# A change to a kernel

A Trainium2 kernel in Tile for eight cores. Each change is traced through the code before it is run; then its result is given, and at the end why.

## The inputs

From the reference program:

~~~python
kernel_name = 'mk_adj_ffn_d1_adj_r2_e1c5f3'
_drawn_inputs = setup_float32
def setup_float32(seed: int=0):
    np.random.seed(seed)
    _w = jnp.asarray
    def _rec_inputs():
        import jax
        import jax.numpy as jnp
        _gk = jax.random.key(0)
        x = -0.0002928 + 1 * jax.random.normal(jax.random.fold_in(_gk, 1), (4096, 256), jnp.float32)
        _w = (1.0 + jnp.arange(4096, dtype=jnp.float32)) ** (-0.5)
        _w = _w / _w.mean()
        _pij = jnp.clip(0.000976562 * _w[:, None] * _w[None, :], 0.0, 1.0)
        _a = jax.random.uniform(jax.random.fold_in(_gk, 2), (4096, 4096)) < _pij
        _a = jnp.logical_or(_a, jnp.eye(4096, dtype=bool))
        _af = _a.astype(jnp.float32)
        _af = _af * jax.random.uniform(jax.random.fold_in(_gk, 3), (4096, 4096), jnp.float32, 0.05, 1)
        adj = _af
        return (x, adj)
    x, adj = _rec_inputs()
    def _L0_gnn_setup():
        import jax, jax.numpy as jnp
        import numpy as np
        N = 4096
        IN_C = 256
        OUT_C = 256
        key = jax.random.key(0)
        k1, k2, k3 = jax.random.split(key, 3)
        x = jax.random.normal(k1, (N, IN_C), dtype=jnp.float32)
        adj = jax.random.uniform(k2, (N, N), dtype=jnp.float32)
        w = jax.random.uniform(k3, (IN_C, OUT_C), dtype=jnp.float32)
        return {'x': x, 'adj': adj, 'w': w}
    _L0_gnn_all = _L0_gnn_setup()
    _L0_gnn_in = {k: v for k, v in _L0_gnn_all.items() if k in ('w',)}
    del _L0_gnn_all
    def _L0_ffn_setup():
        import jax, jax.numpy as jnp
        import numpy as np
        B, S, H, E, K = (8, 2048, 256, 8, 2)
        key = jax.random.key(0)
        ks = jax.random.split(key, 7)
        s_h = 1.0 / np.sqrt(H)
        s_2h = 1.0 / np.sqrt(2 * H)
        return {'x': jax.random.normal(ks[0], (B, S, H), dtype=jnp.float32), 'gate_w': jax.random.uniform(ks[1], (H, E), minval=-s_h, maxval=s_h, dtype=jnp.float32), 'gate_b': jax.random.uniform(ks[2], (E,), minval=-s_h, maxval=s_h, dtype=jnp.float32), 'w1': jax.random.uniform(ks[3], (E, H, 2 * H), minval=-s_h, maxval=s_h, dtype=jnp.float32), 'b1': jax.random.uniform(ks[4], (E, 2 * H), minval=-s_h, maxval=s_h, dtype=jnp.float32), 'w2': jax.random.uniform(ks[5], (E, 2 * H, H), minval=-s_2h, maxval=s_2h, dtype=jnp.float32), 'b2': jax.random.uniform(ks[6], (E, H), minval=-s_2h, maxval=s_2h, dtype=jnp.float32)}
    _L0_ffn_all = _L0_ffn_setup()
    _L0_ffn_in = {k: v for k, v in _L0_ffn_all.items() if k in ('gate_w', 'gate_b', 'w1', 'b1', 'w2', 'b2')}
    del _L0_ffn_all
    return {'x': x, 'adj': adj, 'L0_gnn_w': _L0_gnn_in['w'], 'L0_ffn_gate_w': _L0_ffn_in['gate_w'], 'L0_ffn_gate_b': _L0_ffn_in['gate_b'], 'L0_ffn_w1': _L0_ffn_in['w1'], 'L0_ffn_b1': _L0_ffn_in['b1'], 'L0_ffn_w2': _L0_ffn_in['w2'], 'L0_ffn_b2': _L0_ffn_in['b2']}
def setup_float32(seed=0):
    import zlib
    import numpy as np
    out = dict(_drawn_inputs(seed))
    spreads = {}
    factors = {'L0_ffn_gate_b': 3.717, 'L0_ffn_b1': 8.0, 'L0_ffn_b2': 7.128}
    for name, (base, spread) in spreads.items():
        noise = np.random.default_rng([zlib.crc32(name.encode()), seed]).standard_normal(out[name].shape)
        drawn = base * np.exp(spread * noise) if base else spread * noise
        out[name] = jnp.asarray(drawn.astype(out[name].dtype))
    for name, factor in factors.items():
        out[name] = (out[name] * factor).astype(out[name].dtype)
    return out
def setup_inputs():
    return {k: jnp.asarray(v).astype(jnp.bfloat16) for k, v in setup_float32(0).items()}
~~~

## The kernel

This version passes the check below.

~~~python
from concourse import bass, mybir
from concourse.libnrt import (
    PhysicalAddress,
    get_dma_mask_from_physical,
    logical_to_physical_core_id,
)
from concourse.masks import make_identity
F32 = mybir.dt.float32
BF = mybir.dt.bfloat16
U32 = mybir.dt.uint32
ACT = mybir.ActivationFunctionType
ALU = mybir.AluOpType
AX = mybir.AxisListType
NCORES = 8
P = 128
N = 4096
ROWS = N // NCORES
NT = ROWS // P
C = 256
E = 8
F = 512
NF = F // P
EPS = 1e-5
def input_shard_spec():
    return {"adj": (("core_a", "core_b", "hbm"), None)}
def kernel(tc, ins, outs):
    nc = tc.nc
    x, adj, out = ins["x"], ins["adj"], outs[0]
    groups = [list(range(NCORES))]
    ET = mybir.EngineType
    with (
        tc.sbuf_pool(name="sb", bufs=1) as sb,
        tc.sbuf_pool(name="wk", bufs=2) as wk,
        tc.psum_pool(name="psa", bufs=4) as pa_,
        tc.psum_pool(name="psb", bufs=4) as pb_,
    ):
        nc.scalar.preload_act_table_set("natural_log_exp_and_others")
        HW = ROWS // 2
        TH = NT // 2
        xo = sb.tile([P, NT, C], BF, name="xo")
        identb = sb.tile([P, P], BF, name="identb")
        make_identity(nc, identb[:])
        identf = sb.tile([P, P], F32, name="identf")
        epsc = sb.tile([P, 1], F32, name="epsc")
        nc.vector.memset(epsc[:], EPS)
        CH = 1024
        NCH = N // CH
        nb = CH // P
        a = sb.tile([P, NT, N], BF, name="a")
        xa = sb.tile([P, NCORES, NT, C], BF, name="xa")
        xr = x.rearrange("(r t p) c -> p r t c", t=NT, p=P)
        wg = sb.tile([P, 2, C], BF, name="wg")
        gw = sb.tile([P, 2, E], BF, name="gw")
        gb = sb.tile([1, E], BF, name="gb")
        b1r = sb.tile([E * NF, P], BF, name="b1r")
        b2 = sb.tile([E, C], BF, name="b2")
        w1 = sb.tile([P, E, 2, F], BF, name="w1")
        w2 = sb.tile([P, E, NF, C], BF, name="w2")
        def behind(load, ins_):
            if ins_ is not None:
                tc.add_manual_dep(
                    load.ins, ins_.ins.name,
                    mybir.DependencyInfo(mybir.DependencyClass.Sync, mybir.DependencyReason.DATA),
                    reason="keep the DMA queues short for the exchange",
                )
        def load_a(q, after=None):
            t, c = divmod(q, NCH)
            behind(nc.sync.dma_start(out=a[:, t, c * CH:(c + 1) * CH], in_=adj[t * P:(t + 1) * P, c * CH:(c + 1) * CH]), after)
        def load_x(g, t, after=None):
            behind(nc.sync.dma_start(out=xa[:, 4 * g:4 * g + 4, t, :], in_=xr[:, 4 * g:4 * g + 4, t, :]), after)
        def load_small():
            nc.sync.dma_start(out=wg[:], in_=ins["L0_gnn_w"].rearrange("(k p) c -> p k c", p=P))
            nc.sync.dma_start(out=gw[:], in_=ins["L0_ffn_gate_w"].rearrange("(k p) e -> p k e", p=P))
            nc.sync.dma_start(out=gb[:], in_=ins["L0_ffn_gate_b"].rearrange("(o e) -> o e", o=1))
            nc.sync.dma_start(out=b1r[:], in_=ins["L0_ffn_b1"].rearrange("e (f p) -> (e f) p", p=P))
            nc.sync.dma_start(out=b2[:], in_=ins["L0_ffn_b2"][:, :])
        def load_w(after):
            for g in range(4):
                behind(nc.sync.dma_start(
                    out=w1[:, 2 * g:2 * g + 2, :, :],
                    in_=ins["L0_ffn_w1"][2 * g:2 * g + 2].rearrange("e (k p) f -> p e k f", p=P),
                ), after)
                nc.sync.dma_start(
                    out=w2[:, 2 * g:2 * g + 2, :, :],
                    in_=ins["L0_ffn_w2"][2 * g:2 * g + 2].rearrange("e (k p) c -> p e k c", p=P),
                )
        mv = sb.tile([P, NT, 2], F32, name="mv")
        ve = sb.tile([P, NT], F32, name="ve")
        def stats(hf):
            for t in range(hf * TH, (hf + 1) * TH):
                st = wk.tile([P, 6], F32, name="st")
                nc.vector.bn_stats(out=st[:], in_=xo[:, t, :])
                nc.vector.bn_aggr(out=mv[:, t, :], in_=st[:])
            sl = slice(hf * TH, (hf + 1) * TH)
            nc.vector.tensor_scalar(out=ve[:, sl], in0=mv[:, sl, 1], scalar1=EPS, scalar2=None, op0=ALU.add)
        at = sb.tile([P, N // P, ROWS], BF, name="at")
        degp = sb.tile([P, NT, NCH], F32, name="degp")
        deg = sb.tile([P, NT], F32, name="deg")
        dinv = sb.tile([P, NT], F32, name="dinv")
        sbo = sb.tile([P, 2, 2, TH], F32, name="sbo")
        yo = sb.tile([P, NT, C], BF, name="yo")
        y = sb.tile([P, N // P, C], BF, name="y")
        rvs = [sb.tile([2 * TH * NCORES, P], F32, name=f"rv{hf}") for hf in range(2)]
        sg = sb.tile([P, 2, NCORES, 2 * TH], F32, name="sg")
        pts = {}
        def rowsum(q):
            t, c = divmod(q, NCH)
            junk = wk.tile([P, CH], BF, name="junk")
            nc.vector.tensor_scalar(
                out=junk[:], in0=a[:, t, c * CH:(c + 1) * CH], scalar1=1.0, scalar2=0.0,
                op0=ALU.mult, op1=ALU.add, accum_out=degp[:, t, c:c + 1],
            )
        def flip(q):
            t, c = divmod(q, NCH)
            pts[q] = pa_.tile([P, nb, P], BF, name="pt", tag="A")
            for k in range(nb):
                nc.tensor.transpose(pts[q][:, k, :], a[:, t, c * CH + k * P:c * CH + (k + 1) * P], identb[:])
        def flipped(q):
            t, c = divmod(q, NCH)
            dst = at[:, c * nb:(c + 1) * nb, t * P:(t + 1) * P]
            if q == 7:
                nc.vector.tensor_copy(dst, pts.pop(q)[:])
            else:
                nc.scalar.activation(dst, pts.pop(q)[:], ACT.Copy)
        def scales_a(hf):
            sl = slice(hf * TH, (hf + 1) * TH)
            nc.vector.tensor_reduce(out=deg[:, sl], in_=degp[:, sl, :], axis=AX.X, op=ALU.add)
            q = wk.tile([P, TH], F32, name="q")
            nc.vector.scalar_tensor_tensor(out=q[:], in0=deg[:, sl], scalar=1.0, in1=ve[:, sl], op0=ALU.add, op1=ALU.mult)
            lq = wk.tile([P, TH], F32, name="lq")
            nc.scalar.activation(lq[:], q[:], ACT.Ln)
            nc.scalar.activation(sbo[:, hf, 0, :], lq[:], ACT.Exp, scale=-0.5)
            nc.vector.scalar_tensor_tensor(
                out=sbo[:, hf, 1, :], in0=mv[:, sl, 0], scalar=-1.0, in1=sbo[:, hf, 0, :], op0=ALU.mult, op1=ALU.mult
            )
        def scales_b(cc, hf):
            sbp = pa_.tile([2 * TH, P], F32, name="sbp", tag="A")
            flip_sb = nc.tensor.transpose(sbp[:], sbo[:, hf, :, :].rearrange("p a t -> p (a t)"), identf[:])
            sbt = wk.tile([2 * TH, P], F32, name="sbt")
            nc.vector.tensor_copy(sbt[:], sbp[:])
            inc = cc.remote_dma_broadcast_einops(rvs[hf][:], sbt[:], remote_sem=cc.sems[hf], repeat="R p f -> S (R p) f")
            return inc, flip_sb
        def own(hf):
            sl = slice(hf * TH, (hf + 1) * TH)
            for tt in range(TH):
                t = hf * TH + tt
                nc.gpsimd.tensor_scalar(
                    out=yo[:, t, :], in0=xo[:, t, :], scalar1=sbo[:, hf, 0, tt:tt + 1], scalar2=sbo[:, hf, 1, tt:tt + 1],
                    op0=ALU.mult, op1=ALU.add,
                )
            ld = wk.tile([P, TH], F32, name="ld")
            nc.scalar.activation(ld[:], deg[:, sl], ACT.Ln, bias=1.0)
            nc.scalar.activation(dinv[:, sl], ld[:], ACT.Exp, scale=-0.5)
        def spread(hf):
            sgp = pa_.tile([P, NCORES, 2 * TH], F32, name="sgp", tag="A")
            nc.tensor.transpose(
                sgp[:].rearrange("p r q -> p (r q)"), rvs[hf][:], identf[0:2 * TH * NCORES, 0:2 * TH * NCORES]
            )
            nc.vector.tensor_copy(sg[:, hf, :, :], sgp[:])
        def scaled(hf, tt, r, eng):
            o, i = y[:, r * NT + hf * TH + tt, :], xa[:, r, hf * TH + tt, :]
            sc, bi = sg[:, hf, r, tt:tt + 1], sg[:, hf, r, TH + tt:TH + tt + 1]
            if eng is nc.scalar:
                nc.scalar.activation(o, i, ACT.Identity, scale=sc, bias=bi)
            else:
                eng.tensor_scalar(out=o, in0=i, scalar1=sc, scalar2=bi, op0=ALU.mult, op1=ALU.add)
        ac = [[pb_.tile([P, HW], F32, name=f"ac{half}{k}", tag="B") for k in range(2)] for half in range(2)]
        aggT = sb.tile([P, 2, ROWS], BF, name="aggT")
        JS = [(r, tt) for g in range(2) for tt in range(TH) for r in range(4 * g, 4 * g + 4)]
        def gnn(hf, half, w0, w1_, js):
            for r, tt in js:
                J = r * NT + hf * TH + tt
                for k in range(2):
                    nc.tensor.matmul(
                        ac[half][k][:, w0:w1_], lhsT=y[:, J, k * P:(k + 1) * P],
                        rhs=at[:, J, half * HW + w0:half * HW + w1_],
                        start=(hf == 0 and (r, tt) == JS[0]),
                        stop=(hf == 1 and (r, tt) == JS[-1]),
                    )
        def gnn_own(half):
            for k in range(2):
                for t in range(half * TH, (half + 1) * TH):
                    nc.tensor.matmul(
                        ac[half][k][:, (t - half * TH) * P:(t - half * TH + 1) * P], lhsT=yo[:, t, k * P:(k + 1) * P], rhs=identb[:],
                        start=False, stop=False,
                    )
        def gnn_out(half):
            i0 = half * HW
            nc.vector.tensor_copy(aggT[:, 0, i0:i0 + HW], ac[half][0][:])
            nc.scalar.activation(aggT[:, 1, i0:i0 + HW], ac[half][1][:], ACT.Copy)
        xm1 = sb.tile([P, NT, C], F32, name="xm1")
        h = sb.tile([P, NT, C], F32, name="h")
        acc = sb.tile([P, NT, C], F32, name="acc")
        ob = sb.tile([P, NT, C], BF, name="ob")
        xnT = sb.tile([P, 2, ROWS], BF, name="xnT")
        wt = sb.tile([P, NT, E], F32, name="wt")
        iota8 = sb.tile([P, E], F32, name="iota8")
        ones1 = sb.tile([1, P], BF, name="ones1")
        b1T = sb.tile([P, E * NF], F32, name="b1T")
        gbuf = sb.tile([P, NCORES - 1, NT, C], BF, name="gbuf")
        zs, tmp = {}, {}
        def ep_z(t, pool, tag):
            zs[t] = pool.tile([P, C], F32, name="z", tag=tag)
            for k in range(2):
                nc.tensor.matmul(
                    zs[t][:], lhsT=aggT[:, k, t * P:(t + 1) * P], rhs=wg[:, k, :], start=(k == 0), stop=(k == 1)
                )
            ex = wk.tile([P, C], F32, name="ex")
            nc.scalar.activation(ex[:], zs[t][:], ACT.Exp, scale=dinv[:, t:t + 1])
            m = wk.tile([P, C], F32, name="m")
            nc.vector.scalar_tensor_tensor(
                out=m[:], in0=ex[:], scalar=1.0, in1=xm1[:, t, :], op0=ALU.min, op1=ALU.add
            )
            tmp[t] = m
        def ep_h(t):
            rl = wk.tile([P, C], F32, name="rl")
            nc.scalar.activation(rl[:], zs.pop(t)[:], ACT.Relu, scale=dinv[:, t:t + 1])
            nc.vector.tensor_add(h[:, t, :], tmp.pop(t)[:], rl[:])
            st = wk.tile([P, 6], F32, name="st2")
            nc.vector.bn_stats(out=st[:], in_=h[:, t, :])
            mv2 = wk.tile([P, 2], F32, name="mv2")
            nc.vector.bn_aggr(out=mv2[:], in_=st[:])
            tmp[t] = mv2
        def ep_n(t):
            mv2 = tmp.pop(t)
            rs = wk.tile([P, 1], F32, name="rs")
            nc.scalar.activation(rs[:], mv2[:, 1:2], ACT.Ln, bias=epsc[:])
            rs2 = wk.tile([P, 1], F32, name="rs2")
            nc.scalar.activation(rs2[:], rs[:], ACT.Exp, scale=-0.5)
            xn = wk.tile([P, C], BF, name="xn")
            nc.vector.tensor_scalar(
                out=xn[:], in0=h[:, t, :], scalar1=mv2[:, 0:1], scalar2=rs2[:], op0=ALU.subtract, op1=ALU.mult
            )
            tmp[t] = xn
        def ep_t(t, pool, tag):
            xn = tmp.pop(t)
            px = pool.tile([P, 2, P], BF, name="px", tag=tag)
            for k in range(2):
                nc.tensor.transpose(px[:, k, :], xn[:, k * P:(k + 1) * P], identb[:])
            nc.vector.tensor_copy(xnT[:, :, t * P:(t + 1) * P], px[:])
        def gate_top(ts, pool, tag):
            n = len(ts)
            lg = pool.tile([P, n, E], F32, name="lg", tag=tag)
            for i, t in enumerate(ts):
                for k in range(2):
                    nc.tensor.matmul(
                        lg[:, i, :], lhsT=xnT[:, k, t * P:(t + 1) * P], rhs=gw[:, k, :], start=(k == 0), stop=False
                    )
                nc.tensor.matmul(lg[:, i, :], lhsT=ones1[:], rhs=gb[:], start=False, stop=True)
            ls = wk.tile([P, n, E], F32, name="ls")
            nc.vector.tensor_copy(ls[:], lg[:])
            mx = wk.tile([P, n, E], F32, name="mx")
            ix = wk.tile([P, n, E], U32, name="ix")
            for i in range(n):
                nc.vector.max_with_indices(mx[:, i, :], ix[:, i, :], ls[:, i, :])
            gg = wk.tile([P, 2, n], F32, name="gg")
            dm = wk.tile([P, n], F32, name="dm")
            nc.vector.tensor_sub(dm[:], mx[:, :, 1], mx[:, :, 0])
            e2 = wk.tile([P, n], F32, name="e2")
            nc.scalar.activation(e2[:], dm[:], ACT.Exp)
            ixf = wk.tile([P, 2, n], F32, name="ixf")
            nc.vector.tensor_copy(ixf[:], ix[:, :, 0:2].rearrange("p n j -> p j n"))
            tmp["gate"] = (gg, e2, ixf)
        def gate_w(ts):
            n = len(ts)
            gg, e2, ixf = tmp.pop("gate")
            oh = wk.tile([P, 2, n, E], F32, name="oh")
            nc.vector.tensor_tensor(
                out=oh[:].rearrange("p j n e -> p (j n) e"),
                in0=iota8[:].unsqueeze(1).to_broadcast([P, 2 * n, E]),
                in1=ixf[:].rearrange("p j n -> p (j n)").unsqueeze(2).to_broadcast([P, 2 * n, E]),
                op=ALU.is_equal,
            )
            p1 = wk.tile([P, n], F32, name="p1")
            nc.vector.tensor_scalar(out=p1[:], in0=e2[:], scalar1=1.0, scalar2=None, op0=ALU.add)
            nc.vector.reciprocal(gg[:, 0, :], p1[:])
            nc.vector.tensor_mul(gg[:, 1, :], gg[:, 0, :], e2[:])
            nc.vector.tensor_tensor(
                out=oh[:].rearrange("p j n e -> p (j n) e"), in0=oh[:].rearrange("p j n e -> p (j n) e"),
                in1=gg[:].rearrange("p j n -> p (j n)").unsqueeze(2).to_broadcast([P, 2 * n, E]),
                op=ALU.mult,
            )
            nc.vector.tensor_add(wt[:, ts[0]:ts[0] + n, :], oh[:, 0, :, :], oh[:, 1, :, :])
        def gate_b(ts, pool, tag):
            n = len(ts)
            wp = pool.tile([E, n, P], F32, name="wp", tag=tag)
            for i, t in enumerate(ts):
                nc.tensor.transpose(wp[:, i, :], wt[:, t, :], identf[:])
            wT = wk.tile([E, n, P], BF, name="wT")
            nc.vector.tensor_copy(wT[:], wp[:])
            tmp["wT"] = wT
        def gate_h(ts, base, pool, tag):
            n = len(ts)
            wT = tmp.pop("wT")
            bp = pool.tile([P, n, C], F32, name="bp", tag=tag)
            for i in range(n):
                nc.tensor.matmul(bp[:, i, :], lhsT=wT[:, i, :], rhs=b2[:], start=True, stop=True)
            nc.vector.tensor_add(base[:, ts[0]:ts[0] + n, :], base[:, ts[0]:ts[0] + n, :], bp[:])
        hTs = {}
        def moe_up(ts, e):
            i0, w = ts[0] * P, len(ts) * P
            hT = wk.tile([P, NF, w], BF, name="hT", tag=f"hT{w}")
            hTs[ts[0], e] = hT
            for f in range(NF):
                hp = pa_.tile([P, w], F32, name="hp", tag="A")
                for k in range(2):
                    nc.tensor.matmul(
                        hp[:], lhsT=w1[:, e, k, f * P:(f + 1) * P], rhs=xnT[:, k, i0:i0 + w],
                        start=(k == 0), stop=(k == 1),
                    )
                bias = b1T[:, e * NF + f:e * NF + f + 1]
                if len(ts) == 1 and f == 3:
                    nc.vector.tensor_scalar(out=hT[:, f, :], in0=hp[:], scalar1=bias, scalar2=0.0, op0=ALU.add, op1=ALU.max)
                else:
                    nc.scalar.activation(hT[:, f, :], hp[:], ACT.Relu, bias=bias)
        def moe_down(ts, e):
            hT = hTs.pop((ts[0], e))
            for n, t in enumerate(ts):
                yp = pb_.tile([P, C], F32, name="yp", tag="B")
                for f in range(NF):
                    nc.tensor.matmul(
                        yp[:], lhsT=hT[:, f, n * P:(n + 1) * P], rhs=w2[:, e, f, :],
                        start=(f == 0), stop=(f == NF - 1),
                    )
                src = h if e == 0 else acc
                dst = ob if e == E - 1 else acc
                nc.vector.scalar_tensor_tensor(
                    out=dst[:, t, :], in0=yp[:], scalar=wt[:, t, e:e + 1], in1=src[:, t, :],
                    op0=ALU.mult, op1=ALU.add,
                )
        ORD = {ET.PE, ET.Activation, ET.DVE, ET.Pool, ET.SP}
        with (
            tc.collective(replica_groups=groups, shared_outs=[v[:] for v in rvs], sems=2) as cc,
            tc.manual_schedule(engines=ORD),
        ):
            def load_own(hf):
                nc.sync.dma_start(
                    out=xo[:, hf * TH:(hf + 1) * TH, :],
                    in_=x[bass.ds(pid_s * ROWS + hf * HW, HW), :].rearrange("(t p) c -> p t c", p=P),
                )
            for q in range(4):
                load_a(q)
            pid_s = nc.sync.partition_id()
            load_own(0)
            for q in range(4, 10):
                load_a(q)
            load_x(0, 0)
            load_x(0, 1)
            def warm(n):
                for _ in range(n):
                    nc.tensor.matmul(ac[1][1][:], lhsT=identb[:], rhs=a[:, 0, 0:HW], start=True, stop=True)
            for q in range(4):
                rowsum(q)
                flip(q)
                if q > 0:
                    flipped(q - 1)
                if q == 0:
                    nc.vector.tensor_copy(identf[:], identb[:])
            stats(0)
            for q in (4, 5):
                rowsum(q)
                flip(q)
                flipped(q - 1)
            rowsum(6)
            flip(6)
            rowsum(7)
            flip(7)
            flipped(5)
            scales_a(0)
            flipped(6)
            flip(8)
            inc0, gate0 = scales_b(cc, 0)
            load_x(1, 0, after=gate0)
            load_x(1, 1)
            load_own(1)
            for q in range(10, 16):
                load_a(q)
            for g in range(2):
                for t in range(TH, NT):
                    load_x(g, t)
            load_small()
            flipped(7)
            flipped(8)
            flip(9)
            flipped(9)
            own(0)
            rowsum(8)
            warm(4)
            cc.wait_inc(cc.sems[0], inc0, acquire=[rvs[0][:]])
            spread(0)
            warm(3)
            def first(n0, n1):
                for n in range(n0, n1):
                    r, tt = JS[n]
                    scaled(0, tt, r, nc.gpsimd if n % 3 == 2 else nc.vector)
                    gnn(0, 0, 0, HW, JS[n:n + 1])
            def cross(c):
                gnn(0, 1, 0, HW, [(r, tt) for r in (2 * c, 2 * c + 1) for tt in range(TH)])
            first(0, 8)
            first(8, 12)
            flip(10)
            flipped(10)
            first(12, 16)
            rowsum(9)
            stats(1)
            rowsum(10)
            for q in (11, 12):
                rowsum(q)
                flip(q)
                flipped(q)
            gnn_own(0)
            for q in (13, 14):
                rowsum(q)
                flip(q)
            rowsum(15)
            scales_a(1)
            flipped(13)
            cross(0)
            flipped(14)
            inc1, gate1 = scales_b(cc, 1)
            flip(15)
            flipped(15)
            load_w(gate1)
            own(1)
            cross(1)
            cc.wait_inc(cc.sems[1], inc1, acquire=[rvs[1][:]])
            spread(1)
            cross(2)
            for n, (r, tt) in enumerate(JS):
                scaled(1, tt, r, nc.vector)
            nc.gpsimd.tensor_scalar(out=xm1[:], in0=xo[:], scalar1=-1.0, scalar2=None, op0=ALU.add)
            for e in range(E):
                nc.gpsimd.memset(iota8[:, e:e + 1], float(e))
            nc.gpsimd.memset(ones1[:], 1.0)
            nc.gpsimd.memset(gbuf[:], 0.0)
            gnn(1, 0, 0, HW, JS)
            gnn_out(0)
            gnn_own(1)
            gnn(1, 1, 0, HW, JS[0:1])
            ep_z(0, pa_, "A")
            ep_z(1, pa_, "A")
            cross(3)
            ep_h(0)
            ep_h(1)
            ep_n(0)
            ep_n(1)
            gnn(1, 1, 0, HW, JS[1:13])
            b1p = pa_.tile([P, E * NF], BF, name="b1p", tag="A")
            nc.tensor.transpose(b1p[:], b1r[:], identb[0:E * NF, 0:E * NF])
            ep_t(0, pa_, "A")
            nc.vector.tensor_copy(b1T[:], b1p[:])
            gnn(1, 1, 0, HW, JS[13:16])
            ep_t(1, pa_, "A")
            gnn_out(1)
        outr = out.rearrange("(r t p) c -> p r t c", t=NT, p=P)
        parts = [[0, 1], [2], [3]]
        units = [(ts, e) for ts in parts for e in range(E)]
        B = (pb_, "B")
        side = [
            lambda: ep_z(2, *B),
            lambda: ep_h(2),
            lambda: ep_z(3, *B),
            lambda: ep_n(2),
            lambda: ep_h(3),
            lambda: ep_t(2, *B),
            lambda: ep_n(3),
            lambda: gate_b([0, 1], *B),
            lambda: ep_t(3, *B),
            lambda: gate_h([0, 1], acc, *B),
            lambda: gate_top([2, 3], *B),
            None,
            lambda: gate_w([2, 3]),
            lambda: gate_b([2, 3], *B),
            None,
            lambda: gate_h([2, 3], h, *B),
        ]
        def aside():
            job = side.pop(0) if side else None
            if job:
                job()
        MO = {ET.PE, ET.Activation, ET.DVE}
        NEAR = 4
        def gather(n, t0, t1):
            for arm in tc.SwitchCoreId([ET.Pool], n=128):
                rank = arm.logical % NCORES
                base = arm.logical - rank
                dst_phys = logical_to_physical_core_id(base, arm.node_id_4)
                if rank == 0:
                    cc.wait_entry_barrier(synchronizes=[gbuf[:]])
                    for g, (r0, r1) in enumerate(((1, NEAR), (NEAR, NCORES))):
                        total = 0
                        for r in range(r0, r1):
                            src = logical_to_physical_core_id(base + r, arm.node_id_4)
                            total += bin(get_dma_mask_from_physical(src, dst_phys)).count("1")
                        cc.wait_inc(cc.sems[2 * n + g], total, acquire=[gbuf[:, r0 - 1:r1 - 1, t0:t1, :]])
                else:
                    pa = PhysicalAddress.from_phys(dst_phys, node_id=arm.node_id_4)
                    cc.remote_dma(
                        gbuf[:, rank - 1, t0:t1, :],
                        ob[:, t0:t1, :],
                        remote_sem=cc.sems[2 * n + (rank >= NEAR)],
                        pid=pa.pnc,
                        routing_id=pa.rid,
                        dma_engine_mask=get_dma_mask_from_physical(arm.pa.phys, dst_phys),
                    )
        def store(t0, t1):
            with tc.If(pid_s == 0):
                nc.sync.dma_start(out=outr[:, 0, t0:t1, :], in_=ob[:, t0:t1, :])
                for r0, r1 in ((1, NEAR), (NEAR, NCORES)):
                    for t in range(t0, t1):
                        nc.sync.dma_start(out=outr[:, r0:r1, t, :], in_=gbuf[:, r0 - 1:r1 - 1, t, :])
        with tc.collective(replica_groups=groups, shared_outs=[gbuf[:]], sems=2 * len(parts)) as cc:
            with tc.manual_schedule(engines=MO):
                moe_up(*units[0])
                gate_top([0, 1], *B)
                gate_w([0, 1])
            for n, ts in enumerate(parts):
                with tc.manual_schedule(engines=MO):
                    for e in range(E):
                        u = n * E + e
                        if u + 1 < len(units):
                            moe_up(*units[u + 1])
                        aside()
                        moe_down(*units[u])
                        aside()
                t0, t1 = ts[0], ts[-1] + 1
                gather(n, t0, t1)
                store(t0, t1)
~~~

## The check

Each version is built for the chip and then run in the instruction-level simulator with its race detector on. The run must end, and the outputs must be finite and agree with the reference within bounds. A version can fail by a data race, a semaphore race, a deadlock, NaN or inf, wrong values, a read of memory that it has not written, or a refusal by the build. The simulator fills memory that was never written with NaN and refuses most reads of bytes that still belong to an earlier tile. Tile gives a tile its slot at its first write; tiles of one tag take their slots in the order in which the code first writes them, while other ready work may be reordered; a deadlock over slots is found when the kernel is built.

## Change 1, to the kernel above

~~~diff
--- before.py
+++ after.py
@@ -4,10 +4,11 @@
     get_dma_mask_from_physical,
     logical_to_physical_core_id,
 )
-from concourse.masks import make_identity
+from concourse.masks import make_identity, make_upper_triangular
 F32 = mybir.dt.float32
 BF = mybir.dt.bfloat16
 U32 = mybir.dt.uint32
+I32 = mybir.dt.int32
 ACT = mybir.ActivationFunctionType
 ALU = mybir.AluOpType
 AX = mybir.AxisListType
@@ -21,6 +22,8 @@
 F = 512
 NF = F // P
 EPS = 1e-5
+CAP = 64
+ND = 2
 def input_shard_spec():
     return {"adj": (("core_a", "core_b", "hbm"), None)}
 def kernel(tc, ins, outs):
@@ -53,7 +56,8 @@
         gw = sb.tile([P, 2, E], BF, name="gw")
         gb = sb.tile([1, E], BF, name="gb")
         b1r = sb.tile([E * NF, P], BF, name="b1r")
-        b2 = sb.tile([E, C], BF, name="b2")
+        b2 = sb.tile([P, C], BF, name="b2")
+        nc.gpsimd.memset(b2[:], 0.0)
         w1 = sb.tile([P, E, 2, F], BF, name="w1")
         w2 = sb.tile([P, E, NF, C], BF, name="w2")
         def behind(load, ins_):
@@ -73,7 +77,7 @@
             nc.sync.dma_start(out=gw[:], in_=ins["L0_ffn_gate_w"].rearrange("(k p) e -> p k e", p=P))
             nc.sync.dma_start(out=gb[:], in_=ins["L0_ffn_gate_b"].rearrange("(o e) -> o e", o=1))
             nc.sync.dma_start(out=b1r[:], in_=ins["L0_ffn_b1"].rearrange("e (f p) -> (e f) p", p=P))
-            nc.sync.dma_start(out=b2[:], in_=ins["L0_ffn_b2"][:, :])
+            nc.sync.dma_start(out=b2[0:E, :], in_=ins["L0_ffn_b2"][:, :])
         def load_w(after):
             for g in range(4):
                 behind(nc.sync.dma_start(
@@ -186,7 +190,10 @@
                     )
         def gnn_out(half):
             i0 = half * HW
-            nc.vector.tensor_copy(aggT[:, 0, i0:i0 + HW], ac[half][0][:])
+            if half == 0:
+                nc.vector.tensor_copy(aggT[:, 0, i0:i0 + HW], ac[half][0][:])
+            else:
+                nc.scalar.activation(aggT[:, 0, i0:i0 + HW], ac[half][0][:], ACT.Copy)
             nc.scalar.activation(aggT[:, 1, i0:i0 + HW], ac[half][1][:], ACT.Copy)
         xm1 = sb.tile([P, NT, C], F32, name="xm1")
         h = sb.tile([P, NT, C], F32, name="h")
@@ -195,6 +202,18 @@
         xnT = sb.tile([P, 2, ROWS], BF, name="xnT")
         wt = sb.tile([P, NT, E], F32, name="wt")
         iota8 = sb.tile([P, E], F32, name="iota8")
+        xn = sb.tile([P, NT, C], BF, name="xn")
+        upper = sb.tile([P, P], BF, name="upper")
+        slots = sb.tile([P, CAP], BF, name="slots")
+        HF = N // 2
+        sel = a[:, 0, 0:HF].rearrange("p (t e s) -> p t e s", t=NT, e=E)
+        selw = a[:, 0, HF:N].rearrange("p (t e s) -> p t e s", t=NT, e=E)
+        back = a[:, 1, 0:HF].rearrange("p (g e s) -> p g e s", g=2, e=E)
+        xg = a[:, 2, 0:N].rearrange("p (g k e i s) -> p g k e i s", g=2, k=2, e=E, i=2)
+        ys = a[:, 3, 0:N].rearrange("p (g e c) -> p g e c", g=2, e=E)
+        wT = sb.tile([P, NT, P], BF, name="wT")
+        peak = sb.tile([1, 2], F32, name="peak")
+        over = sb.tile([1, 1], I32, name="over")
         ones1 = sb.tile([1, P], BF, name="ones1")
         b1T = sb.tile([P, E * NF], F32, name="b1T")
         gbuf = sb.tile([P, NCORES - 1, NT, C], BF, name="gbuf")
@@ -227,79 +246,153 @@
             nc.scalar.activation(rs[:], mv2[:, 1:2], ACT.Ln, bias=epsc[:])
             rs2 = wk.tile([P, 1], F32, name="rs2")
             nc.scalar.activation(rs2[:], rs[:], ACT.Exp, scale=-0.5)
-            xn = wk.tile([P, C], BF, name="xn")
             nc.vector.tensor_scalar(
-                out=xn[:], in0=h[:, t, :], scalar1=mv2[:, 0:1], scalar2=rs2[:], op0=ALU.subtract, op1=ALU.mult
-            )
-            tmp[t] = xn
+                out=xn[:, t, :], in0=h[:, t, :], scalar1=mv2[:, 0:1], scalar2=rs2[:], op0=ALU.subtract, op1=ALU.mult
+            )
         def ep_t(t, pool, tag):
-            xn = tmp.pop(t)
             px = pool.tile([P, 2, P], BF, name="px", tag=tag)
             for k in range(2):
-                nc.tensor.transpose(px[:, k, :], xn[:, k * P:(k + 1) * P], identb[:])
+                nc.tensor.transpose(px[:, k, :], xn[:, t, k * P:(k + 1) * P], identb[:])
             nc.vector.tensor_copy(xnT[:, :, t * P:(t + 1) * P], px[:])
-        def gate_top(ts, pool, tag):
-            n = len(ts)
-            lg = pool.tile([P, n, E], F32, name="lg", tag=tag)
-            for i, t in enumerate(ts):
+        def gate_top(p, pool, tag):
+            lg = pool.tile([P, 2, E], F32, name="lg", tag=tag)
+            for i in range(2):
+                t = 2 * p + i
                 for k in range(2):
                     nc.tensor.matmul(
                         lg[:, i, :], lhsT=xnT[:, k, t * P:(t + 1) * P], rhs=gw[:, k, :], start=(k == 0), stop=False
                     )
                 nc.tensor.matmul(lg[:, i, :], lhsT=ones1[:], rhs=gb[:], start=False, stop=True)
-            ls = wk.tile([P, n, E], F32, name="ls")
-            nc.vector.tensor_copy(ls[:], lg[:])
-            mx = wk.tile([P, n, E], F32, name="mx")
-            ix = wk.tile([P, n, E], U32, name="ix")
-            for i in range(n):
-                nc.vector.max_with_indices(mx[:, i, :], ix[:, i, :], ls[:, i, :])
-            gg = wk.tile([P, 2, n], F32, name="gg")
-            dm = wk.tile([P, n], F32, name="dm")
-            nc.vector.tensor_sub(dm[:], mx[:, :, 1], mx[:, :, 0])
-            e2 = wk.tile([P, n], F32, name="e2")
-            nc.scalar.activation(e2[:], dm[:], ACT.Exp)
-            ixf = wk.tile([P, 2, n], F32, name="ixf")
+            mx = wk.tile([P, 2, E], F32, name="mx")
+            ix = wk.tile([P, 2, E], U32, name="ix")
+            for i in range(2):
+                nc.vector.max(mx[:, i, :], lg[:, i, :])
+            for i in range(2):
+                nc.vector.max_index(ix[:, i, :], mx[:, i, :], lg[:, i, :])
+            ixf = wk.tile([P, 2, 2], F32, name="ixf")
             nc.vector.tensor_copy(ixf[:], ix[:, :, 0:2].rearrange("p n j -> p j n"))
-            tmp["gate"] = (gg, e2, ixf)
-        def gate_w(ts):
-            n = len(ts)
-            gg, e2, ixf = tmp.pop("gate")
-            oh = wk.tile([P, 2, n, E], F32, name="oh")
+            oh = wk.tile([P, 2, 2, E], F32, name="oh")
             nc.vector.tensor_tensor(
                 out=oh[:].rearrange("p j n e -> p (j n) e"),
-                in0=iota8[:].unsqueeze(1).to_broadcast([P, 2 * n, E]),
-                in1=ixf[:].rearrange("p j n -> p (j n)").unsqueeze(2).to_broadcast([P, 2 * n, E]),
+                in0=iota8[:].unsqueeze(1).to_broadcast([P, 4, E]),
+                in1=ixf[:].rearrange("p j n -> p (j n)").unsqueeze(2).to_broadcast([P, 4, E]),
                 op=ALU.is_equal,
             )
-            p1 = wk.tile([P, n], F32, name="p1")
+            mk = wk.tile([P, 2, E], BF, name="mk")
+            nc.vector.tensor_add(mk[:], oh[:, 0, :, :], oh[:, 1, :, :])
+            dm = wk.tile([P, 2], F32, name="dm")
+            nc.vector.tensor_sub(dm[:], mx[:, :, 1], mx[:, :, 0])
+            e2 = wk.tile([P, 2], F32, name="e2")
+            nc.scalar.activation(e2[:], dm[:], ACT.Exp)
+            tmp["gate", p] = (e2, oh, mk)
+        def gate_w(p):
+            e2, oh, _ = tmp["gate", p]
+            gg = wk.tile([P, 2, 2], F32, name="gg")
+            p1 = wk.tile([P, 2], F32, name="p1")
             nc.vector.tensor_scalar(out=p1[:], in0=e2[:], scalar1=1.0, scalar2=None, op0=ALU.add)
             nc.vector.reciprocal(gg[:, 0, :], p1[:])
             nc.vector.tensor_mul(gg[:, 1, :], gg[:, 0, :], e2[:])
             nc.vector.tensor_tensor(
                 out=oh[:].rearrange("p j n e -> p (j n) e"), in0=oh[:].rearrange("p j n e -> p (j n) e"),
-                in1=gg[:].rearrange("p j n -> p (j n)").unsqueeze(2).to_broadcast([P, 2 * n, E]),
+                in1=gg[:].rearrange("p j n -> p (j n)").unsqueeze(2).to_broadcast([P, 4, E]),
                 op=ALU.mult,
             )
-            nc.vector.tensor_add(wt[:, ts[0]:ts[0] + n, :], oh[:, 0, :, :], oh[:, 1, :, :])
-        def gate_b(ts, pool, tag):
-            n = len(ts)
-            wp = pool.tile([E, n, P], F32, name="wp", tag=tag)
-            for i, t in enumerate(ts):
-                nc.tensor.transpose(wp[:, i, :], wt[:, t, :], identf[:])
-            wT = wk.tile([E, n, P], BF, name="wT")
-            nc.vector.tensor_copy(wT[:], wp[:])
-            tmp["wT"] = wT
-        def gate_h(ts, base, pool, tag):
-            n = len(ts)
-            wT = tmp.pop("wT")
-            bp = pool.tile([P, n, C], F32, name="bp", tag=tag)
-            for i in range(n):
-                nc.tensor.matmul(bp[:, i, :], lhsT=wT[:, i, :], rhs=b2[:], start=True, stop=True)
-            nc.vector.tensor_add(base[:, ts[0]:ts[0] + n, :], base[:, ts[0]:ts[0] + n, :], bp[:])
+            nc.vector.tensor_add(wt[:, 2 * p:2 * p + 2, :], oh[:, 0, :, :], oh[:, 1, :, :])
+        def gate_b(p, pool, tag):
+            wp = pool.tile([E, 2, P], F32, name="wp", tag=tag)
+            for i in range(2):
+                nc.tensor.transpose(wp[:, i, :], wt[:, 2 * p + i, :], identf[:])
+            nc.vector.tensor_copy(wT[0:E, 2 * p:2 * p + 2, :], wp[:])
+        def rank(p, pool, tag):
+            mk = tmp["gate", p][2]
+            rk = pool.tile([P, 2, 2, E], F32, name="rk", tag=tag)
+            nc.tensor.matmul(rk[:, 0, :, :], lhsT=upper[:], rhs=mk[:], start=True, stop=True)
+            nc.tensor.matmul(rk[0:1, 1, :, :], lhsT=upper[:, P - 1:P], rhs=mk[:], start=True, stop=True)
+            r1 = wk.tile([P, 2, E], BF, name="r1")
+            nc.vector.tensor_tensor(out=r1[:], in0=rk[:, 0, :, :], in1=mk[:], op=ALU.mult)
+            tmp["rank", p] = r1, rk
+        def low(p):
+            return ND if p == 0 else 0
+        def select(p, i):
+            r1, _ = tmp["rank", p]
+            e0 = low(p)
+            nc.vector.tensor_tensor(
+                out=sel[:, 2 * p + i, e0:, :],
+                in0=slots[:].unsqueeze(1).to_broadcast([P, E - e0, CAP]),
+                in1=r1[:, i, e0:].unsqueeze(2).to_broadcast([P, E - e0, CAP]),
+                op=ALU.is_equal,
+            )
+        def count(p):
+            _, rk = tmp["rank", p]
+            nc.vector.tensor_reduce(
+                out=peak[:, p:p + 1], in_=rk[0:1, 1, :, :].rearrange("p n e -> p (n e)"), axis=AX.X, op=ALU.max
+            )
+        def weigh(p, i):
+            e0 = low(p)
+            nc.gpsimd.tensor_tensor(
+                out=selw[:, 2 * p + i, e0:, :], in0=sel[:, 2 * p + i, e0:, :],
+                in1=wt[:, 2 * p + i, e0:].unsqueeze(2).to_broadcast([P, E - e0, CAP]),
+                op=ALU.mult,
+            )
+        def pick(p, i, k, eng, pool, tag):
+            t, e0 = 2 * p + i, low(p)
+            gp = pool.tile([P, E - e0, CAP], F32, name="gp", tag=tag)
+            nc.tensor.matmul(
+                gp[:].rearrange("p e s -> p (e s)"), lhsT=xn[:, t, k * P:(k + 1) * P],
+                rhs=sel[:, t, e0:, :].rearrange("p e s -> p (e s)"), start=True, stop=True,
+            )
+            if eng is nc.scalar:
+                nc.scalar.activation(xg[:, p, k, e0:, i, :], gp[:], ACT.Copy)
+            else:
+                nc.vector.tensor_copy(xg[:, p, k, e0:, i, :], gp[:])
+        def turn(p, pool, tag):
+            e0 = low(p)
+            bk = pool.tile([P, E, P], BF, name="bk", tag=tag)
+            for e in range(e0, E):
+                for i in range(2):
+                    nc.tensor.transpose(bk[i * CAP:(i + 1) * CAP, e, :], selw[:, 2 * p + i, e, :], identb[:])
+            nc.scalar.activation(back[:, p, e0:, :], bk[:, e0:, :], ACT.Copy)
         hTs = {}
-        def moe_up(ts, e):
+        def up(p, e):
+            hT = wk.tile([P, NF, P], BF, name="hT")
+            hTs["s", p, e] = hT
+            for f in range(NF):
+                hp = pa_.tile([P, P], F32, name="hp", tag="A")
+                for k in range(2):
+                    nc.tensor.matmul(
+                        hp[:], lhsT=w1[:, e, k, f * P:(f + 1) * P],
+                        rhs=xg[:, p, k, e, :, :].rearrange("p i s -> p (i s)"),
+                        start=(k == 0), stop=(k == 1),
+                    )
+                bias = b1T[:, e * NF + f:e * NF + f + 1]
+                if p == 1 and f == 3:
+                    nc.vector.tensor_scalar(out=hT[:, f, :], in0=hp[:], scalar1=bias, scalar2=0.0, op0=ALU.add, op1=ALU.max)
+                else:
+                    nc.scalar.activation(hT[:, f, :], hp[:], ACT.Relu, bias=bias)
+        def down(p, e):
+            hT = hTs.pop(("s", p, e))
+            yp = pb_.tile([P, C], F32, name="yp", tag="B")
+            for f in range(NF):
+                nc.tensor.matmul(yp[:], lhsT=hT[:, f, :], rhs=w2[:, e, f, :], start=(f == 0), stop=(f == NF - 1))
+            nc.vector.tensor_copy(ys[:, p, e, :], yp[:])
+        def combine(p, es, bias, dst, src):
+            sums = [pb_.tile([P, C], F32, name=f"sum{i}", tag="B") for i in range(2)]
+            if bias:
+                for i in range(2):
+                    nc.tensor.matmul(sums[i][:], lhsT=wT[:, 2 * p + i, :], rhs=b2[:], start=True, stop=False)
+            for e in es:
+                for i in range(2):
+                    rows = slice(i * CAP, (i + 1) * CAP)
+                    nc.tensor.matmul(
+                        sums[i][:], lhsT=back[rows, p, e, :], rhs=ys[rows, p, e, :],
+                        start=(not bias and e == es[0]), stop=(e == es[-1]),
+                    )
+            for i in range(2):
+                t = 2 * p + i
+                nc.vector.tensor_tensor(out=dst[:, t, :], in0=sums[i][:], in1=src[:, t, :], op=ALU.add)
+        def dense_up(ts, e):
             i0, w = ts[0] * P, len(ts) * P
-            hT = wk.tile([P, NF, w], BF, name="hT", tag=f"hT{w}")
+            hT = wk.tile([P, NF, w], BF, name="hD")
             hTs[ts[0], e] = hT
             for f in range(NF):
                 hp = pa_.tile([P, w], F32, name="hp", tag="A")
@@ -308,12 +401,8 @@
                         hp[:], lhsT=w1[:, e, k, f * P:(f + 1) * P], rhs=xnT[:, k, i0:i0 + w],
                         start=(k == 0), stop=(k == 1),
                     )
-                bias = b1T[:, e * NF + f:e * NF + f + 1]
-                if len(ts) == 1 and f == 3:
-                    nc.vector.tensor_scalar(out=hT[:, f, :], in0=hp[:], scalar1=bias, scalar2=0.0, op0=ALU.add, op1=ALU.max)
-                else:
-                    nc.scalar.activation(hT[:, f, :], hp[:], ACT.Relu, bias=bias)
-        def moe_down(ts, e):
+                nc.scalar.activation(hT[:, f, :], hp[:], ACT.Relu, bias=b1T[:, e * NF + f:e * NF + f + 1])
+        def dense_down(ts, e, dst, src):
             hT = hTs.pop((ts[0], e))
             for n, t in enumerate(ts):
                 yp = pb_.tile([P, C], F32, name="yp", tag="B")
@@ -322,8 +411,6 @@
                         yp[:], lhsT=hT[:, f, n * P:(n + 1) * P], rhs=w2[:, e, f, :],
                         start=(f == 0), stop=(f == NF - 1),
                     )
-                src = h if e == 0 else acc
-                dst = ob if e == E - 1 else acc
                 nc.vector.scalar_tensor_tensor(
                     out=dst[:, t, :], in0=yp[:], scalar=wt[:, t, e:e + 1], in1=src[:, t, :],
                     op0=ALU.mult, op1=ALU.add,
@@ -432,6 +519,9 @@
             for e in range(E):
                 nc.gpsimd.memset(iota8[:, e:e + 1], float(e))
             nc.gpsimd.memset(ones1[:], 1.0)
+            nc.gpsimd.iota(slots[:], pattern=[[1, CAP]], base=1, channel_multiplier=0, allow_small_or_imprecise_dtypes=True)
+            make_upper_triangular(nc, upper[:])
+            nc.gpsimd.memset(wT[:], 0.0)
             nc.gpsimd.memset(gbuf[:], 0.0)
             gnn(1, 0, 0, HW, JS)
             gnn_out(0)
@@ -451,33 +541,12 @@
             nc.vector.tensor_copy(b1T[:], b1p[:])
             gnn(1, 1, 0, HW, JS[13:16])
             ep_t(1, pa_, "A")
+            gate_top(0, pa_, "A")
             gnn_out(1)
         outr = out.rearrange("(r t p) c -> p r t c", t=NT, p=P)
-        parts = [[0, 1], [2], [3]]
-        units = [(ts, e) for ts in parts for e in range(E)]
         B = (pb_, "B")
-        side = [
-            lambda: ep_z(2, *B),
-            lambda: ep_h(2),
-            lambda: ep_z(3, *B),
-            lambda: ep_n(2),
-            lambda: ep_h(3),
-            lambda: ep_t(2, *B),
-            lambda: ep_n(3),
-            lambda: gate_b([0, 1], *B),
-            lambda: ep_t(3, *B),
-            lambda: gate_h([0, 1], acc, *B),
-            lambda: gate_top([2, 3], *B),
-            None,
-            lambda: gate_w([2, 3]),
-            lambda: gate_b([2, 3], *B),
-            None,
-            lambda: gate_h([2, 3], h, *B),
-        ]
-        def aside():
-            job = side.pop(0) if side else None
-            if job:
-                job()
+        A = (pa_, "A")
+        pairs = [[0, 1], [2, 3]]
         MO = {ET.PE, ET.Activation, ET.DVE}
         NEAR = 4
         def gather(n, t0, t1):
@@ -509,20 +578,76 @@
                 for r0, r1 in ((1, NEAR), (NEAR, NCORES)):
                     for t in range(t0, t1):
                         nc.sync.dma_start(out=outr[:, r0:r1, t, :], in_=gbuf[:, r0 - 1:r1 - 1, t, :])
-        with tc.collective(replica_groups=groups, shared_outs=[gbuf[:]], sems=2 * len(parts)) as cc:
+        with tc.collective(replica_groups=groups, shared_outs=[gbuf[:]], sems=2 * len(pairs)) as cc:
             with tc.manual_schedule(engines=MO):
-                moe_up(*units[0])
-                gate_top([0, 1], *B)
-                gate_w([0, 1])
-            for n, ts in enumerate(parts):
+                for e in range(ND):
+                    dense_up(pairs[0], e)
+                    if e == 0:
+                        rank(0, *B)
+                        select(0, 0)
+                        select(0, 1)
+                        gate_w(0)
+                        ep_z(2, *B)
+                    else:
+                        dense_down(pairs[0], e - 1, acc, h if e == 1 else acc)
+                for i in range(2):
+                    for k in range(2):
+                        pick(0, i, k, nc.scalar, *A)
+                dense_down(pairs[0], ND - 1, acc, h if ND == 1 else acc)
+                weigh(0, 0)
+                weigh(0, 1)
+                side = [
+                    lambda: ep_z(3, *B),
+                    lambda: ep_h(2),
+                    lambda: ep_h(3),
+                    lambda: (ep_n(2), ep_n(3)),
+                    lambda: (ep_t(2, *B), ep_t(3, *B)),
+                    lambda: gate_top(1, *B),
+                    lambda: (rank(1, *B), select(1, 0), select(1, 1)),
+                    lambda: (count(0), count(1)),
+                    lambda: (gate_w(1), weigh(1, 0), weigh(1, 1)),
+                    lambda: [pick(1, 0, k, nc.scalar, *A) for k in range(2)],
+                    lambda: [pick(1, 1, k, nc.scalar, *A) for k in range(2)],
+                    lambda: (turn(0, *B), gate_b(0, *B)),
+                ]
+                def aside():
+                    if side:
+                        side.pop(0)()
+                up(0, ND)
+                for e in range(ND, E):
+                    aside()
+                    if e + 1 < E:
+                        up(0, e + 1)
+                    aside()
+                    down(0, e)
+                while side:
+                    aside()
+                up(1, 0)
+                turn(1, *B)
+                gate_b(1, *B)
+                pk = wk.tile([1, 1], F32, name="pk")
+                nc.vector.tensor_tensor(out=pk[:], in0=peak[:, 0:1], in1=peak[:, 1:2], op=ALU.max)
+                nc.vector.tensor_copy(over[:], pk[:])
+            most = nc.values_load(over[:], engines=(ET.PE, ET.Activation, ET.DVE), min_val=0, max_val=P)
+            with tc.If(most > CAP):
                 with tc.manual_schedule(engines=MO):
-                    for e in range(E):
-                        u = n * E + e
-                        if u + 1 < len(units):
-                            moe_up(*units[u + 1])
-                        aside()
-                        moe_down(*units[u])
-                        aside()
-                t0, t1 = ts[0], ts[-1] + 1
-                gather(n, t0, t1)
-                store(t0, t1)
+                    nc.vector.memset(back[:], 0.0)
+                    for p, ts in enumerate(pairs):
+                        base = acc if p == 0 else h
+                        for e in range(low(p), E):
+                            dense_up(ts, e)
+                            dense_down(ts, e, base, base)
+            with tc.manual_schedule(engines=MO):
+                combine(0, range(ND, E), True, ob, acc)
+            gather(0, 0, 2)
+            store(0, 2)
+            with tc.manual_schedule(engines=MO):
+                for e in range(E):
+                    if e + 1 < E:
+                        up(1, e + 1)
+                    down(1, e)
+                    if e == 6:
+                        combine(1, range(6), True, h, h)
+                combine(1, range(6, E), False, ob, h)
+            gather(1, 2, 4)
+            store(2, 4)
~~~

### Trace

**1. The hunks in order.**
- Imports, `I32`, `CAP = 64`, `ND = 2`.
- `b2` becomes `[P, C]`, zeroed on Pool, with the DMA into rows 0:8.
- `gnn_out(1)` moves its copy of `ac[1][0]` to ScalarE.
- New tiles: `xn`, `upper`, `slots`, `wT`, `peak`, `over`. Five views lie inside `a`: `sel`, `selw`, `back`, `xg`, `ys`.
- `ep_n`/`ep_t` use the persistent `xn`. `gate_top` reads its logits from PSUM.
- New helpers: `rank`, `select`, `count`, `weigh`, `pick`, `turn`, `up`, `down`, `combine`. The old expert loop becomes `dense_up`/`dense_down`.
- The Pool queue gains an iota, a triangular mask and a memset of `wT`. `gate_top(0)` moves into the first schedule on tag "A".
- The final section has two pairs, `sems=4`, a `side` list of 12, `values_load`, an `If`, and two gathers.

**2. Views in `a`.** `sel` and `selw` hold 4·8·64 = 2048 elements each, the two halves of row 0. `back` holds 2·8·128 = 2048. `xg` holds 2·2·8·2·64 = 4096, and `ys` 2·8·256 = 4096. All fit and are disjoint. Does anything still read the adjacency there? `flip(15)`, `rowsum(15)` and `warm` come earlier in the code, and the views belong to the same tile, so its access history orders each write after the earlier reads of the same bytes. Closed.

**3. `b2` and `wT`.** `combine` contracts over 128 partitions: `lhsT=wT[:, 2 * p + i, :], rhs=b2[:]`. Rows 8..127 need finite bytes in both. `nc.gpsimd.memset(b2[:], 0.0)` and `nc.gpsimd.memset(wT[:], 0.0)` supply them; the DMA fills `b2[0:E]` and `gate_b` fills `wT[0:E, 2p:2p+2]`. No NaN row remains.

**4. Gate.** `max` reads `lg[:, i, :]` with eight elements. `max_index` reads `mx` in SBUF and `lg` in PSUM, so one PSUM tensor. `ix` feeds `ixf`, then `oh`, then `mk` in bf16 with values 0 or 1. `e2` is popped nowhere, and `gate_w` and `rank` both read `tmp["gate", p]`, so no key is missing. `iota8` and `ones1` are written on Pool before `gate_top(0)`. `ep_t` no longer pops `tmp`, and `ep_n` no longer sets it. Consistent.

**5. Ranks.** `rk[:, 0]` = upperᵀ·mk. If `upper` includes its diagonal, row m holds the inclusive count of choosers among tokens 0..m, at most 128 and exact in bf16. Multiplying by `mk` zeroes the others. `slots` is 1..64 (`base=1`), so a first chooser matches slot 0 and zero matches none. Column `upper[:, P - 1:P]` is then all ones, giving the total. The default diagonal of `make_upper_triangular` is not printed; the verdict takes no position on that line beyond noting that base 1 presumes it. The second `start=True` clears bits in quadrant 0 of the bank, not data, as the Trainium skill's PSUM page states, and neither group accumulates further. Both results stay readable.

**6. Picking.** For p=0, e0=2: `gp` is [128, 6, 64] fp32 = 1536 bytes; for p=1 it is 2048 bytes, one bank. `xg[:, p, k, e0:, i, :]` receives it. `up(0, 2)` reads `xg[:, 0, k, 2]`, a contiguous run of 128. Experts 0 and 1 of pair 0 are never read from `xg`, `back` or `ys`, since `up(0, ND)` and `combine(0, range(ND, E), ...)` begin at 2.

**7. Turning.** `bk` is [128, 8, 128] bf16 = 2048 bytes. Each transpose of [128, 64] lands at partition 0 or 64, a legal column tile start; output dtype equals input dtype. Rows of 128 bf16 are even and aligned, so each pair of half-words is in place. The copy reads `bk[:, e0:, :]`, exactly what was written.

**8. Combining.** `lhsT=back[rows, p, e, :]` and `rhs=ys[rows, p, e, :]` share start partition 0 or 64. Could two row tiles write one bank? `sums[0]` takes only rows 0:64 and `sums[1]` only rows 64:128, in separate tiles and so separate banks. The bias matmul spans all rows and overlaps either row group, so it is not a disjoint row tile running beside them. In `combine(1, range(6, E), False, ob, h)`, `start` is true at e=6 for both i. Flags are right.

**9. Values.** The dense part gives acc = h + w0·y0 + w1·y1 for pair 0. `combine` adds the bias through `wT` and the other six experts weighted through `back`. Empty slots make `ys` finite (ReLU of b1, then w2) and meet a zero column in `back`. Pair 1 adds experts 0..5 plus bias into `h`, then 6 and 7 into `ob`. Each expert counts once. Weights and `ys` are now rounded to bf16, an error near the output's own rounding.

**10. Overflow.** Could more than 64 tokens of a tile choose one expert and be dropped? `count` takes the maximum over all experts; `most > CAP` then zeroes `back` and runs the dense loop over experts 2..7 into `acc` and 0..7 into `h`. The later `combine` adds zeros and the bias. Either branch gives the right sum. `over` is written from `pk` before `values_load`, and the body uses only PE, Activation and DVE, the engines loaded.

**11. Slots of "B" (4).** `rk` of pair 0 is held from `rank(0)` until `count(0)`, the eighth side job; does it starve others?
- After `ep_z(2)`: rk0 and z2 held; `dense_down(0)` uses the other two, released by DVE in order.
- e=2: `ep_z(3)` takes a third, one left; `ep_h(2)` frees z2 before `down(0, 2)` needs one.
- e=3: `ep_h(3)` frees z3. e=4: two `px`, one `lg`, each consumed at once.
- e=5: rk1 joins rk0, then `count(0), count(1)` frees both before `down(0, 5)`.
- e=7: `turn(0)`, `gate_b(0)`, then `down(0, 7)`.

Slots come from a free pool, so a long holder does not block rotation. No wait closes a cycle. The list has 12 jobs for 6·2 calls.

**12. Slots of "A" and `wk`.** `hp` and `gp` are drained by ScalarE in the order PE writes them. `hT` has two buffers: `up(0, e+1)` comes while `hT` of e is live, then `down(0, e)` frees it. `up(1, 0)` stays live across the `If`, whose body uses only the tag `hD`. `mv2` and `m` have at most two live. Closed.

**13. Pool work.** `weigh` multiplies SBUF by SBUF, with no PSUM operand. `turn` reads `selw` afterwards through a tracked dependency. The gathers depend on `ob` written later, so `weigh` is not behind them.

**14. Semaphores.** `gather(0, 0, 2)` uses sems 0 and 1, `gather(1, 2, 4)` uses 2 and 3, out of `2 * len(pairs)` = 4. The local `rank` inside `gather` shadows the function only there. `gbuf` regions of the two gathers are disjoint in t.

**15. Space.** Persistent growth is `xn` 2048, `wT` 1024, `upper` 256, `slots` 128 and trifles, about 3.5 KiB; the previous large tiles sum to roughly 173 KB, and `wk` stays below about 22 KB. The total is well under 208 KiB.

**16. Weighing.** No fault was traced. The riskiest new access is the long-held `rk` in "B", closed by `lambda: (count(0), count(1))` running before `down(0, 5)`. The remaining doubts are the unseen mask default and the `If` across three engines with live tiles. The forecast is a pass.

Verdict before the run: it passes the check (chance of passing: 73 in 100).

### Result

The version passed the check.

## Why change 1 passed

A near version was refused by the build:

~~~text
ValueError: Not enough space for pool "wk" with 18.5 kb per partition, max_allocated=0 in MemoryType.SB. There was 7.8125 kb per partition left
Pool allocated at kernel.py:42
~~~

From that version to this one:

~~~diff
--- before.py
+++ after.py
@@ -206,9 +206,10 @@
         upper = sb.tile([P, P], BF, name="upper")
         slots = sb.tile([P, CAP], BF, name="slots")
-        sel = sb.tile([P, NT, E, CAP], BF, name="sel")
-        selw = sb.tile([P, NT, E, CAP], BF, name="selw")
-        back = sb.tile([P, 2, E, P], BF, name="back")
-        xg = sb.tile([P, 2, 2, E, 2, CAP], BF, name="xg")
-        ys = sb.tile([P, 2, E, C], BF, name="ys")
+        HF = N // 2
+        sel = a[:, 0, 0:HF].rearrange("p (t e s) -> p t e s", t=NT, e=E)
+        selw = a[:, 0, HF:N].rearrange("p (t e s) -> p t e s", t=NT, e=E)
+        back = a[:, 1, 0:HF].rearrange("p (g e s) -> p g e s", g=2, e=E)
+        xg = a[:, 2, 0:N].rearrange("p (g k e i s) -> p g k e i s", g=2, k=2, e=E, i=2)
+        ys = a[:, 3, 0:N].rearrange("p (g e c) -> p g e c", g=2, e=E)
         wT = sb.tile([P, NT, P], BF, name="wT")
         peak = sb.tile([1, 2], F32, name="peak")
~~~

The place most likely to break is SBUF space. The near version gave `sel`, `selw`, `back`, `xg` and `ys` tiles of their own: 4096 + 4096 + 4096 + 8192 + 8192 = 28672 bytes, or 28 KiB per partition. The message says that `wk` needs 18.5 KiB and 7.8125 KiB was left, so 10.6875 KiB was missing. The lines that differ are exactly those five allocations. Here they become views such as `sel = a[:, 0, 0:HF].rearrange(...)`, so 35.8125 KiB should be left for `wk` and 17.3125 KiB to spare, if nothing else differs. The rule is the builder's: every pool's slots must fit in the space left.

Reuse is sound only if the adjacency block is dead. The last readers of `a` in the code are `rowsum(15)` and `flip(15)`, both ahead of `select(0, 0)`, the first writer of a view. Tile tracks the accesses to a tile, and the views stay in the tile `a`, so each overwrite waits for the earlier reads of the bytes that it overwrites. The five views are disjoint: halves of row 0, half of row 1, row 2 and row 3. Of pair 0, experts 0 and 1 are never written by `pick` or `down`, and `combine(0, range(ND, E), True, ob, acc)` never reads them.

On a chip. No chip run of this version is shown, and a pass in the simulator leaves that open.

The trace in hindsight. The forecast was right. Step 2 decided it, showing that the views are disjoint and follow the last reads of `a`; step 15 supplies the space.

Step 12 is false twice. It says "`hp` and `gp` are drained by ScalarE", but `if p == 1 and f == 3` sends one `hp` in four of pair 1 in `up` to VectorE. It also says "whose body uses only the tag `hD`", but `dense_up` and `dense_down` in the `If` also take `hp` on "A" and `yp` on "B".

Step 9 says that empty slots "meet a zero column in `back`". The zero column is in `selw`; `turn` transposes it, so in `back` an empty slot is a zero row, and the conclusion stands.

Step 5 left the diagonal of `make_upper_triangular` open; the pass supports the inclusive count that `base=1` needs only where the `most > CAP` branch did not run, since that branch zeroes `back`. Whether it ran is not shown.

To carry over. When scratch is moved into a buffer that has gone dead, add up the bytes it saves against the space the later pools need, and check that the last read of the old contents precedes the first write of each view and that the views do not overlap.
